# A change to a kernel

A Trainium2 kernel in raw Bass. Each change is traced through the code before it is run; then its result is given, and at the end why.

## The inputs

The reference program's inputs, by name, type and shape:

~~~text
x: float32 [16, 100, 256]
ctx_768: float32 [16, 361, 192]
mask_BxS2_bf1: bool [16, 361]
L0_attn_Wqkv: float32 [768, 256]
L0_attn_bqkv: float32 [768]
L0_attn_Wr: float32 [257, 16]
L0_attn_br: float32 [257]
L0_xattn_W_Q: float32 [256, 256]
L0_xattn_W_K: float32 [192, 256]
L0_xattn_W_V: float32 [192, 256]
L0_xattn_W_O: float32 [256, 256]
L0_xattn_ln_lat_g: float32 [256]
L0_xattn_ln_lat_b: float32 [256]
L0_xattn_ln_in_g: float32 [192]
L0_xattn_ln_in_b: float32 [192]
L0_ffn_U1: float32 [256, 64]
L0_ffn_V1: float32 [64, 1024]
L0_ffn_b1: float32 [1024]
L0_ffn_U2: float32 [1024, 64]
L0_ffn_V2: float32 [64, 256]
L0_ffn_b2: float32 [256]
L1_attn_qkv_w: float32 [768, 256]
L1_attn_qkv_b: float32 [768]
L1_attn_out_w: float32 [256, 256]
L1_attn_out_b: float32 [256]
L1_xattn_Wq: float32 [256, 256]
L1_xattn_Wk: float32 [192, 256]
L1_xattn_Wv: float32 [192, 256]
L1_xattn_Wo: float32 [256, 256]
L1_ffn_router_w: float32 [8, 256]
L1_ffn_router_b: float32 [8]
L1_ffn_w_up: float32 [8, 512, 256]
L1_ffn_w_down: float32 [8, 256, 512]
L1_ffn_shared_w_up: float32 [1, 512, 256]
L1_ffn_shared_w_down: float32 [1, 256, 512]
~~~

## The kernel

This version passes the check below. Parts that the changes do not touch are left out, as marked.

~~~python
from contextlib import ExitStack
import concourse.bass as bass
from concourse import mybir
from concourse.alu_op_type import AluOpType as ALU
ACT = mybir.ActivationFunctionType
AX = mybir.AxisListType.X
F32, BF16, U8 = mybir.dt.float32, mybir.dt.bfloat16, mybir.dt.uint8
F32R = mybir.dt.float32r
B, T, D = 16, 100, 256
S, DC = 361, 192
G = 4
GT = G * T
C = D // 128
CK = DC // 2
JT = [(0, 128), (128, 128), (256, S - 256)]
FF, RANK = 1024, 64
E, F = 8, 512
NE = E + 1
FC = F // 128
# ... lines 20 to 29 left out
USES = {
    "pk0": dict(X0=1, S0=3, P1=3, X1=1, C1=1 + 9, X2=1, F2=1, X3=1, S3=3, P4=4, X4=1, C4=1 + 4, X5=1, M5=1),
    "pk1": dict(X0=1, S0=1, X1=1, C1=1, X2=1, X3=1, S3=1, X4=1, C4=1, X5=1, M5=E),
    "pa": dict(S0=G + 7 + 32 + 1, C1=32 + 3, F2=4, S3=G + 16 + 3, C4=64 + 3, M5=1 + 2 + 4),
    "pb": dict(S0=6 + 16, C1=24, F2=8, S3=16, C4=48, M5=NE * FC),
# ... lines 35 to 38 left out
def nth(ring, phase, i):
    before = 0
    for name, uses in USES[ring].items():
        if name == phase:
            assert i < uses, (ring, phase, i)
            return before + i + 1
        before += uses
    raise KeyError(phase)
# ... lines 47 to 79 left out
CROSS_TAIL = [("out", 0), ("out", 1), ("out", 2), ("norm", 0)]
PACKED = [("wq1", 128, [C, D]), ("wk1", CK, [2, D]), ("wv1", CK, [2, D]), ("wo1", 128, [C, D]), ("lat_gb", 128, [4]), ("in_gb", CK, [4]),
          ("u1", 128, [C, 128]), ("v1", 128, [FF]), ("u2", 128, [FF // 128, 128]), ("v2", 128, [D]), ("b1c", 128, [FF // 128]),
          ("wqkv3", 128, [C, 3 * D]), ("bqk3", 128, [4]), ("wo3", 128, [C, D]),
          ("wq4", 128, [C, D]), ("wk4", CK, [2, D]), ("wv4", CK, [2, D]), ("wo4", 128, [C, D]), ("rw", 128, [C, E])]
# ... lines 85 to 89 left out
class Self:
    heads, scale, hgs, keys, tiles, lead = 16, 0.25, 4, T, [(0, T)], 2
    def __init__(self, phase, relative, steps, last, tail, then):
        self.p, self.relative, self.steps, self.last, self.tail, self.then = phase, relative, steps, last, tail, then
class Cross:
    keys, tiles, relative, last, tail, then = S, JT, False, {}, CROSS_TAIL, None
# ... lines 96 to 102 left out
def beside(L, b, hg, slot):
# ... lines 104 to 118 left out
    if b == G - 1:
        found += [(name, i, L.then, 0) for name, i in L.last.get((hg, slot), [])]
    return found
def tail_of(L):
    return [(name, i, L, G - 1) if name in ("out", "norm") else (name, i, L.then, 1) for name, i in L.tail]
# ... lines 124 to 150 left out
def decoder(nc, a, out):
    with ExitStack() as ctx:
        def sb(name, shape, dt=F32):
            return ctx.enter_context(nc.sbuf_tensor(name, shape, dt))
        def sb_both(name, shape):
            with nc.sbuf_tensor(name, shape, F32) as plain:
                pass
            return plain, sb(name + "_r", shape, F32R)
        def sem(name):
            return ctx.enter_context(nc.semaphore(name))
        packed = sb("packed", [128, sum(size(shape) for _, _, shape in PACKED)])
        w, at = {}, 0
        for name, parts, shape in PACKED:
            view = packed[0:parts, at:at + size(shape)]
            if len(shape) == 2:
                view = view.rearrange("p (c n) -> p c n", c=shape[0])
            w[name] = view
            at += size(shape)
        lat_gb, in_gb = w["lat_gb"], w["in_gb"]
        u1, v1, u2, v2, b1c, rw = (w[k] for k in ("u1", "v1", "u2", "v2", "b1c", "rw"))
        wqkv = {0: sb("wqkv0", [128, C, 3 * D]), 3: w["wqkv3"]}
        bqk = {0: sb("bqk0", [128, 4]), 3: w["bqk3"]}
        bv = {0: sb("bv0", [T, D]), 3: sb("bv3", [T, D])}
        wq, wk, wv = ({li: w[f"{k}{li}"] for li in (1, 4)} for k in ("wq", "wk", "wv"))
        wo = {li: w[f"wo{li}"] for li in (1, 3, 4)}
# ... lines 176 to 182 stand in the diff
        negones = sb("negones", [T, 128], BF16)
        ones32 = sb("ones32", [128, 32])
        neghalf = sb("neghalf", [128, 4])
        alibi = sb("alibi", [T, 16, T], BF16)
        wstack = sb("wstack", [NSTACK + 3, NR], BF16)
        rowmask = sb("rowmask", [T, B * S], U8)
        colmask = sb("colmask", [128, 3, B], U8)
        experts, experts_r = sb_both("experts", [128, WSLOTS, 2048])
        x = sb("x", [T, G, D])
        z = sb("z", [T, G, D])
        xT = sb("xT", [128, C, GT])
        qT = sb("qT", [128, C, GT])
        kT = sb("kT", [128, C, GT])
        kTb = sb("kTb", [128, C, GT], BF16)
        v16 = sb("v16", [T, G, 16, 32])
        qbd, qbd_r = sb_both("qbd", [128, 2, 16 * T])
        qbdb = sb("qbdb", [128, 2, 16 * T + HALO], BF16)
        shift = sb("shift", [T, 2, 16])
        dshift = sb("dshift", [T, 4, 4 * T], BF16)
        pT = sb("pT", [128, 3, 3, 4 * T])
        oT = sb("oT", [128, 4, T])
        rec = sb("rec", [T, 16])
        o = sb("o", [T, D])
        onT = sb("onT", [128, C, T])
        y = sb("y", [T, 2, D])
        bn6, bn6_cx = sb("bn6", [128, 4, 6]), sb("bn6_cx", [128, 3, 6])
        mv = sb("mv", [128, 4, 3, 2])
        vare = sb("vare", [128, 4, 3])
        rstd = sb("rstd", [128, 4, 3])
        UNION = 51200
        union, union_r = sb_both("union", [128, UNION // 4])
        def region(start, parts, shape, dt):
            size, n = (2 if dt == BF16 else 4), 1
            for s in shape:
                n *= s
            assert start % 4 == 0 and start + n * size <= UNION
            v = (union_r if dt == F32R else union)[0:parts, start // 4:(start + n * size) // 4]
            if dt == BF16:
                v = v.bitcast(dt)
            if len(shape) > 1:
                names = "abcd"[:len(shape)]
                v = v.rearrange(f"p ({' '.join(names)}) -> p {' '.join(names)}",
                                **{k: s for k, s in zip(names, shape)})
            return v
        pos = region(0, T, [16 * G, T], F32)
        qstack = region(25600, NSTACK + 3, [16, GT], BF16)
        s0 = qbd[0:T].rearrange("p s (h t) -> p s h t", h=16)
        k_rest = region(0, 128, [C, S], F32)
        k_low = region(2888, 128, [2, C, S], BF16)
        q4stack = qbd[:].rearrange("p s n -> p (s n)").bitcast(BF16).rearrange("p (h t) -> p h t", h=16)
        k4stack = experts[:].rearrange("p s n -> p (s n)").bitcast(BF16)[:, 0:2 * 16 * (S + 1)].rearrange("p (s h k) -> p s h k", s=2, h=16)
        k0stack = experts[:].rearrange("p s n -> p (s n)").bitcast(BF16)[:, 0:16 * GT].rearrange("p (h t) -> p h t", h=16)
        kxT = region(0, 128, [2, C, S], F32)
        kxTb = region(5776, 128, [2, C, S + 1], BF16)
        vx = region(8672, 128, [2, 3, 512], F32)
        cT = region(20960, CK, [2, 2, S], F32)
        cx = region(42496, 128, [2, 3, DC], F32)
        rowbias = region(26736, T, [2, S], F32)
        colbias = region(29624, 128, [2, 4], F32)
        hid = region(29696, 128, [8, GT], F32)
# ... lines 243 to 253 stand in the diff
        pieces = pT[:, 0].rearrange("p a n -> p (a n)").bitcast(BF16).rearrange("p (s c t) -> p s c t", s=3, c=C)
        rest = pT[:, 1, 0:C, :]
        k0_pieces = pT[:, 2].rearrange("p a n -> p (a n)").bitcast(BF16).rearrange("p (s c t) -> p s c t", s=3, c=C)
        k0_dram = nc.dram_tensor("k0_pieces", (3, D, GT), BF16).ap()
        kp_dram = nc.dram_tensor("k_pieces", (2, 3, D, S), BF16).ap()
        qp_dram = nc.dram_tensor("q_pieces", (3, D, GT), BF16).ap()
        banks = {r: [ctx.enter_context(nc.psum_tensor(f"{r}_{i}", [128, 512], F32)) for i in range(n)]
                 for r, n in DEPTH.items()}
        def bank(ring, n):
            return banks[ring][(n - 1) % DEPTH[ring]]
        w_const, w_self0, w_packed = sem("w_const"), sem("w_self0"), sem("w_packed")
        w_self3, w_cross4, w_router = sem("w_self3"), sem("w_cross4"), sem("w_router")
        made = sem("made")
        x_in, y_out = sem("x_in"), sem("y_out")
        group_sems = []
        def gsem(name):
            s = sem(name)
            group_sems.append(s)
            return s
        full = {r: gsem(f"{r}_full") for r in DEPTH}
        done = {r: gsem(f"{r}_done") for r in DEPTH}
        pv_done = gsem("pv_done")
        cx_in = [gsem("cx_in0"), gsem("cx_in1")]
        cT_in = [gsem("cT_in0"), gsem("cT_in1")]
        pieces_out, qstack_in = gsem("pieces_out"), gsem("qstack_in")
# ... lines 279 to 285 stand in the diff
        q_high, q_mid = gsem("q_high"), gsem("q_mid")
        q_rest = gsem("q_rest")
        k0_made, k0_out, k0_in = gsem("k0_made"), gsem("k0_out"), gsem("k0_in")
        k_high, k_mid = gsem("k_high"), gsem("k_mid")
        k_split = gsem("k_split")
        k_out, k4_in = gsem("k_out"), [gsem("k4_in0"), gsem("k4_in1")]
        q4_in = [gsem("q4_in0"), gsem("q4_in1")]
        kTb_made = gsem("kTb_made")
        qbdb_made = gsem("qbdb_made")
        qbd_made = gsem("qbd_made")
        dshift_made = gsem("dshift_made")
        var_made = gsem("var_made")
        rstd_made = gsem("rstd_made")
        ln_done = gsem("ln_done")
        z_made = gsem("z_made")
        cz_made = gsem("cz_made")
        bias_made = gsem("bias_made")
        gated = gsem("gated")
        logit_made, exp_made = gsem("logit_made"), gsem("exp_made")
        comb_made = gsem("comb_made")
        vx_ones = gsem("vx_ones")
        dve_step, pool_step = gsem("dve_step"), gsem("pool_step")
        LN = {"S0": 0, "C1": 4, "F2": 8, "S3": 12, "C4": 16, "M5": 20}
        asked = [("S0", 0), ("z", 0), ("S0", 1), ("cx", 0), ("z", 1), ("S0", 2), ("cx", 1), ("z", 2), ("S0", 3), ("z", 3)]
        asked += [("cx", 2), ("cx", 3)] + [("C1", b) for b in range(G)]
        for ph in ("F2", "S3", "C4", "M5"):
# ... lines 312 to 345 left out
        def wait_half_used(engine, k):
# ... lines 347 to 349 left out
            else:
                engine.wait_ge(full["pb"], nth("pb", "M5", e * FC + FC - 1))
# ... lines 352 to 362 left out
        with nc.Block() as block:
# ... lines 364 to 375 left out
            def _(act):
# ... lines 377 to 384 left out
                act.dma_start(sele[:], a["sele"]).then_inc(w_router, 16)
                act.dma_start(rb[:], a["rb"].partition_broadcast(T)).then_inc(w_router, 16)
            @block.vector
            def _(dve):
# ... lines 389 to 406 left out
                nc.vector.tensor_tensor(r, table, hb, ALU.subtract).then_inc(made, 1)
# ... lines 408 to 410 left out
                nc.vector.tensor_tensor(r2, r, mb, ALU.subtract).then_inc(made, 1)
# ... lines 412 to 420 left out
        with nc.Fori(0, B // G, 1) as g:
            with nc.Block() as block:
                @block.sync
                def _(sync):
# ... lines 425 to 453 left out
                    for b in range(G):
# ... lines 455 to 466 left out
                        if b == 1:
# ... lines 468 to 471 left out
                            for part, (t0, t1) in enumerate(((0, T), (T, GT))):
# ... lines 473 to 480 left out
                    for b in range(G):
                        sync.wait_ge(ln_done, LN["M5"] + b + 1)
                        sync.dma_start(out[bass.ds(g * G + b, 1)].rearrange("a t d -> (a t) d"), x[:, b, :]).then_inc(y_out, 16)
                @block.tensor
                def _(pe):
                    mm = nc.tensor.matmul
                    def claim(ring, n):
                        if n > DEPTH[ring]:
                            pe.wait_ge(done[ring], n - DEPTH[ring])
                        return bank(ring, n)
                    def transpose_x(ph, src, ready, counts, batches):
                        for b in batches:
                            pe.wait_ge(ready, counts[b])
                            for c, ring in enumerate(("pk0", "pk1")):
                                n = nth(ring, ph, 0)
                                p = claim(ring, n) if b == 0 else bank(ring, n)
# ... lines 497 to 502 left out
                    def project_T(ring, n, w, col):
                        p = claim(ring, n)
                        for k in range(C):
                            last = mm(p[:, 0:GT], w[:, k, col:col + 128], xT[:, k, :], start=(k == 0), stop=(k == C - 1))
                        last.then_inc(full[ring], 1)
                    def self_project(li, L):
# ... lines 509 to 512 left out
                        for i in range(G):
                            n = v_fill(L, i)
                            p = claim("pa", n)
                            for k in range(C):
                                last = mm(p[0:T, 0:D], xT[:, k, i * T:(i + 1) * T], wqkv[li][:, k, 2 * D:3 * D], start=(k == 0), stop=(k == C - 1))
                            last.then_inc(full["pa"], 1)
                    def positions():
                        pe.wait_ge(qstack_in, 16 * len(PIECES))
                        pe.wait_ge(pool_step, 1)
                        for k in range(13):
# ... lines 523 to 525 left out
                            for i in range(8 * k, min(8 * k + 8, T)):
                                u = i - 8 * k
                                rhs = qstack.rearrange("r h (b t) -> r h b t", b=G)[:, :, :, i]
                                last = mm(p[:, 64 * u:64 * u + 64], wstack[:, REL0 - i:REL0 - i + 128], rhs, start=True, stop=True)
# ... lines 530 to 546 left out
                    def keys(L, b, i):
# ... lines 548 to 552 left out
                        for k in range(2):
                            last = mm(p[:, 0:S], wk_l[:, k, i * 128:(i + 1) * 128], cT[:, b % 2, k, :], start=(k == 0), stop=(k == 1))
                        last.then_inc(full["pk0"], 1)
                    def values(L, b, i):
# ... lines 557 to 560 left out
                        for k in range(2):
                            last = mm(p[0:J, 0:D], cT[:, b % 2, k, j0:j0 + J], wv_l[:, k, :], start=(k == 0), stop=(k == 1))
# ... lines 563 to 565 left out
                    def content(b, hg):
                        p = claim("pa", pa_content(b, hg))
                        for u in range(4):
                            h = 4 * hg + u
                            last = mm(p[0:T, u * T:(u + 1) * T], k0stack[0:NSTACK, h, b * T:(b + 1) * T], qstack[0:NSTACK, h, b * T:(b + 1) * T], start=True, stop=True)
                        last.then_inc(full["pa"], 1)
                    def rows(L, b, hg):
# ... lines 573 to 583 left out
                        mm(p[:, 0:4 * T], identb[0:T, :], alibi[:, 4 * hg:4 * hg + 4, :].rearrange("p h t -> p (h t)"), start=True, stop=True)
                        for u in range(4):
                            h = 4 * hg + u
                            last = mm(p[:, u * T:(u + 1) * T], qbdb[:, s, h * T:h * T + 128], kTb[:, h // 8, b * T:(b + 1) * T],
                                      start=False, stop=True, skip_group_check=True)
                        last.then_inc(full["pa"], 1)
                    def head(L, b, h):
# ... lines 591 to 595 left out
                        mm(claim("pa", pa_max(L, b, h))[:, 0:S], qbdb[:, b % 2, h * T:h * T + 128], kxTb[:, b % 2, h // (L.heads // C), 0:S],
                           start=True, stop=True).then_inc(full["pa"], 1)
                    def exp_scores(L, b, hg, j):
# ... lines 599 to 603 left out
                        if L.relative:
                            mm(p, ident[0:T, 0:T], s0[:, s, 4 * hg:4 * hg + 4, :].rearrange("p h t -> p (h t)"), start=True, stop=False)
                        elif L is CROSS4:
# ... lines 607 to 612 left out
                            mm(p, negones[:, 0:J], dshift[:, d % 4, :], start=True, stop=True)
                            for u in range(4):
                                h = 4 * hg + u
                                last = mm(p[:, u * T:(u + 1) * T], k4stack[0:NSTACK, s, h, j0:j0 + J], q4stack[0:NSTACK, h, b * T:(b + 1) * T],
# ... lines 617 to 619 left out
                        else:
                            chunk = 4 * hg // (L.heads // C)
                            k = kT[:, chunk, b * T:(b + 1) * T] if isinstance(L, Self) else kxT[:, s, chunk, j0:j0 + J]
                            mm(p, k, qbd[:, s, hg * 4 * T:(hg + 1) * 4 * T], start=True, stop=False)
                            if isinstance(L, Self):
                                mm(p, identb[0:T, 0:T], alibi[:, 4 * hg:4 * hg + 4, :].rearrange("p h t -> p (h t)"), start=False, stop=False)
                        if j == 0:
                            pe.wait_ge(dshift_made, d + 1)
                        mm(p, negones[:, 0:J], dshift[:, d % 4, :], start=False, stop=True).then_inc(full["pb"], 1)
                    def times_v(L, b, hg, j):
                        d = hg_of(L, b, hg)
                        slot, p = d % 3, bank("po", 1)
# ... lines 632 to 641 left out
                        for u in range(4):
# ... lines 643 to 647 left out
                            last = mm(p[32 * u:32 * u + 32, hg * T:(hg + 1) * T], v, pT[0:J, slot, j, u * T:(u + 1) * T],
                                      start=(j == 0), stop=(j == last_tile), skip_group_check=True)
                        if L is CROSS1:
                            for u in range(4):
                                last = mm(p[32 * u:32 * u + 32, (2 + hg) * T:(3 + hg) * T], ones32[0:J, :], pT[0:J, slot, j, u * T:(u + 1) * T],
# ... lines 653 to 655 left out
                    def epilogue(L, li, b, part):
# ... lines 657 to 672 left out
                        else:
# ... lines 674 to 676 left out
                            for c in range(C):
                                last = mm(p[0:T, 0:D], onT[:, c, :], wo[li][:, c, :], start=(c == 0), stop=(c == C - 1))
# ... lines 679 to 741 left out
                    for i in range(NF + LAG):
                        if i < NF:
                            n = nth("pb", "F2", i)
                            mm(claim("pb", n)[:, 0:GT], v1[:, i * 128:(i + 1) * 128], ptok, start=True, stop=True).then_inc(full["pb"], 1)
                        if i >= LAG:
# ... lines 747 to 750 left out
                            last = mm(bank("po", 1)[:, 0:GT], u2[:, f, :], hid[:, f, :], start=(f == 0), stop=(f == NF - 1))
                    last.then_inc(full["po"], 1)
                    pe.wait_ge(done["po"], n_po)
                    for b in range(G):
                        p = claim("pa", nth("pa", "F2", b))
                        mm(p[0:T, 0:D], qtok[:, b * T:(b + 1) * T], v2[:], start=True, stop=True).then_inc(full["pa"], 1)
# ... lines 757 to 769 left out
                    n = nth("pa", "M5", 0)
                    p = claim("pa", n)
                    for b in range(G):
                        for k in range(C):
                            last = mm(p[0:T, b * E:(b + 1) * E], xT[:, k, b * T:(b + 1) * T], rw[:, k, :], start=(k == 0), stop=(k == C - 1))
                    last.then_inc(full["pa"], 1)
                    pe.wait_ge(x_lo, 1)
                    yb = [claim("pa", nth("pa", "M5", 1 + i)) for i in range(C)]
                    chunks = NE * FC
                    for i in range(chunks + LAG):
                        if i < chunks:
                            e, f = divmod(i, FC)
                            if f == 0:
                                pe.wait_ge(half_lo, 2 * e + 1)
                            p = claim("pb", nth("pb", "M5", i))
                            steps = [(w.rearrange("p (c f) -> p c f", c=C)[:, c, f * 128:(f + 1) * 128], x_parts[:, x, c, :])
                                     for x, w in three_products(half_parts(2 * e)) for c in range(C)]
                            for k, (w, xs) in enumerate(steps):
                                last = mm(p[:, 0:GT], w, xs, start=(k == 0), stop=(k == len(steps) - 1))
                            last.then_inc(full["pb"], 1)
                        if i >= LAG:
                            u = i - LAG
                            e, f = divmod(u, FC)
                            pe.wait_ge(hid_lo_made, u + 1)
                            if f == 0:
                                pe.wait_ge(half_lo, 2 * e + 2)
                            h_parts = [hid_hi[:, u % 4, :], hid_lo[:, u % 4, :]]
                            steps = [(w.rearrange("p (f d) -> p f d", f=FC)[:, f, :], h_parts[x]) for x, w in three_products(half_parts(2 * e + 1))]
                            for k, (w, hs) in enumerate(steps):
                                for c in range(C):
                                    last = mm(yb[c][:, 0:GT], w[:, c * 128:(c + 1) * 128], hs, start=(u == 0 and k == 0), stop=(u == chunks - 1 and k == 2))
                                    if u == chunks - 1 and k == 2:
                                        last.then_inc(full["pa"], 1)
                            if f == FC - 1 and e + WSLOTS < NE:
                                last.then_inc(down_used, 1)
                        if i == FC:
                            pe.wait_ge(comb_made, 1)
                            p = claim("pk0", nth("pk0", "M5", 0))
                            for b in range(G):
                                last = nc.tensor.transpose(p[0:E, b * T:(b + 1) * T], comb[:, 11, b, :], ident[0:T, 0:T])
                            last.then_inc(full["pk0"], 1)
# ... lines 811 to 821 stand in the diff
                        p = claim("pa", nth("pa", "M5", 1 + C + b))
                        for c in range(C):
                            last = nc.tensor.transpose(p[0:T, c * 128:(c + 1) * 128], yT[:, c, b * T:(b + 1) * T], ident[:, :])
                        last.then_inc(full["pa"], 1)
                @block.scalar
                def _(act):
                    fn = nc.scalar.activation
                    def copy_xT(ph):
                        n = nth("pk0", ph, 0)
                        act.wait_ge(full["pk0"], n)
                        fn(xT[:, 0, :], bank("pk0", n)[:, 0:GT], ACT.Copy).then_inc(done["pk0"], 1)
                    def project_q(L):
                        for c in range(C):
                            ring, n = q_fill(L, c)
                            act.wait_ge(full[ring], n)
                            if L is CROSS4:
                                fn(pieces[:, 0, c, :], bank(ring, n)[:, 0:GT], ACT.Copy).then_inc(q_high, 1)
                            fn(qT[:, c, :], bank(ring, n)[:, 0:GT], ACT.Copy).then_inc(done[ring], 1)
                        if L is CROSS4:
                            act.wait_ge(q_rest, 1)
                            fn(pieces[:, 1], rest[:], ACT.Copy).then_inc(q_mid, 1)
                    def self_project(li, L):
                        for i in range(2 * C):
# ... lines 845 to 847 left out
                            fn(dst, bank(ring, n)[:, 0:GT], ACT.Identity, bias=bqk[li][:, i:i + 1]).then_inc(done[ring], 1)
                    def do(steps):
                        for name, i, M, bb in steps:
                            if name == "turn":
                                n = kv_fill(M, bb, "pk0", 0)
                                act.wait_ge(full["pk0"], n)
                                fn(cT[:, bb % 2, 0, :], bank("pk0", n)[0:CK, 0:S], ACT.Identity, bias=in_gb[:, 2:3], scale=in_gb[:, 0:1]).then_inc(done["pk0"], 1)
                            elif name == "keys" and M is CROSS4:
# ... lines 856 to 859 left out
                                fn(kxTb[:, bb % 2, i, 0:S], bank("pk0", n)[:, 0:S], ACT.Copy).then_inc(k_high, 1)
                            elif name == "values":
# ... lines 862 to 864 left out
                                src = bank("pk1", n)[0:J, 0:D]
                                if M is CROSS1:
                                    fn(vx[0:J, bb % 2, i, 0:D], src, ACT.Copy).then_inc(done["pk1"], 1)
                                else:
                                    act.wait_ge(vx_ones, 1)
                                    fn(vx[0:J, bb % 2, i, :].rearrange("p (h d) -> p h d", h=16)[:, :, 0:16], src.rearrange("p (h d) -> p h d", h=16),
                                       ACT.Copy).then_inc(done["pk1"], 1)
                            elif name == "split":
                                act.wait_ge(done["pk0"], kv_fill(M, bb, "pk0", i))
                                fn(k_low[:, 0, i, :], k_rest[:, i, :], ACT.Copy).then_inc(k_mid, 1)
                            elif name == "keys":
                                n = kv_fill(M, bb, "pk0", (1 if M is CROSS1 else 0) + i)
                                act.wait_ge(full["pk0"], n)
                                fn(kxT[:, bb % 2, i, :], bank("pk0", n)[:, 0:S], ACT.Copy).then_inc(done["pk0"], 1)
                    def attention(L):
                        for u in range(G * L.hgs):
# ... lines 881 to 884 left out
                            for j, (j0, J) in enumerate(L.tiles):
                                n = pb_exp(L, b, hg, j)
                                act.wait_ge(full["pb"], n)
                                src, dst = bank("pb", n)[0:J, 0:4 * T], pT[0:J, d % 3, j, :]
                                scale = 1.0 if L.relative else L.scale
                                if L is CROSS4:
                                    if hg == 0 and j == 0:
                                        act.wait_ge(bias_made, 3 * b + 3)
                                    fn(dst, src, ACT.Exp, bias=colbias[0:J, b % 2, j:j + 1], scale=scale).then_inc(done["pb"], 1)
                                else:
                                    fn(dst, src, ACT.Exp, scale=scale).then_inc(done["pb"], 1)
# ... lines 896 to 901 left out
                    def heads_out(L, b):
                        act.wait_ge(pv_done, hg_of(L, b, L.hgs - 1) + 1)
                        fn(oT[:].rearrange("p h t -> p (h t)"), bank("po", 1)[:, 0:4 * T], ACT.Copy).then_inc(done["po"], 1)
                    def half_high(k):
# ... lines 906 to 908 left out
                        fn(half_parts(k)[0], half(k), ACT.Copy).then_inc(half_hi, 1)
# ... lines 910 to 912 left out
                    for k in range(1, 13, 2):
                        n = nth("pb", "S0", k // 2)
                        act.wait_ge(full["pb"], n)
                        fn(pos[:, :, 8 * k:8 * k + 8], bank("pb", n)[0:T, :].rearrange("p (i m) -> p m i", i=8), ACT.Copy).then_inc(done["pb"], 1)
# ... lines 917 to 920 left out
                    fn(xT[:, 0, :], bank("pk0", n)[:, 0:GT], ACT.Identity, bias=lat_gb[:, 2:3], scale=lat_gb[:, 0:1]).then_inc(done["pk0"], 1)
# ... lines 922 to 927 left out
                    fn(ptok, bank("pk0", n)[:, 0:GT], ACT.Copy).then_inc(done["pk0"], 1)
                    for i in range(FF // 128):
                        n = nth("pb", "F2", i)
                        act.wait_ge(full["pb"], n)
                        fn(hid[:, i, :], bank("pb", n)[:, 0:GT], ACT.Gelu_apprx_tanh, bias=b1c[:, i:i + 1]).then_inc(done["pb"], 1)
                    act.wait_ge(full["po"], 1)
                    fn(qtok, bank("po", 1)[:, 0:GT], ACT.Identity, bias=one64[:]).then_inc(done["po"], 1)
                    copy_xT("X3")
                    act.wait_ge(w_self3, 48)
                    self_project(3, SELF3)
                    attention(SELF3)
                    copy_xT("X4")
                    project_q(CROSS4)
                    attention(CROSS4)
                    half_high(0)
                    copy_xT("X5")
                    act.wait_ge(done["pk1"], nth("pk1", "X5", 0))
                    act.wait_ge(done["pk0"], nth("pk0", "X5", 0))
                    fn(x_parts[:, 0], xT[:], ACT.Copy).then_inc(x_hi, 1)
                    half_high(1)
                    act.wait_ge(logit_made, 1)
                    fn(comb[:, 2, :, :].rearrange("p b e -> p (b e)"), comb[:, 1, :, :].rearrange("p b e -> p (b e)"), ACT.Exp).then_inc(exp_made, 1)
                    for k in range(2, 4):
                        half_high(k)
                    for i in range(NE * FC + 1):
                        if i < NE * FC:
# ... lines 954 to 960 stand in the diff
                        if i > 0:
                            if i - 1 < FC:
                                act.wait_ge(done["pb"], nth("pb", "M5", i - 1))
                            else:
                                act.wait_ge(gated, i - FC)
                            fn(hid_hi[:, (i - 1) % 4, :], hid[:, (i - 1) % 4, :], ACT.Copy).then_inc(hid_hi_made, 1)
                        if i % FC in (1, 3) and i // FC + 2 <= NE:
                            k = 2 * (i // FC + 1) + (i % FC == 3)
                            if k >= 4:
                                half_high(k)
                @block.gpsimd
                def _(pool):
                    steps = [0]
                    def block_diagonal(L, b):
                        for c in range(C):
                            ins = nc.gpsimd.tensor_tensor(*q_operands(L, b, c, qbd), ALU.mult)
                        ins.then_inc(qbd_made, 1)
                    def q_bf16(L, b):
                        if b > 1:
                            pool.wait_ge(full["pa"], pa_max(L, b - 2, L.heads - 1))
                        else:
# ... lines 982 to 1056 left out
                    for k in range(2 * NE):
                        pool.wait_ge(half_hi, k + 1)
                        nc.gpsimd.tensor_tensor(half_parts(k)[1], half(k), half_parts(k)[0].bitcast(F32), ALU.subtract).then_inc(half_lo, 1)
                    for b in range(G):
                        inverse_std("M5", b)
                @block.vector
                def _(dve):
                    v = nc.vector
                    steps = [0]
                    def then(ins):
                        ins.then_inc(dve_step, 1)
                        steps[0] += 1
                        dve.wait_ge(dve_step, steps[0])
                    def copy_xT(ph):
                        n = nth("pk1", ph, 0)
                        dve.wait_ge(full["pk1"], n)
                        v.tensor_copy(xT[:, 1, :], bank("pk1", n)[:, 0:GT]).then_inc(done["pk1"], 1)
                    def moments(src, what, b):
                        r = ASK[(what, b)]
                        then(v.bn_stats(bn6[0:T, r % 4, :], src))
                        v.bn_aggr(mv[0:T, r % 4, 0, :], bn6[0:T, r % 4, :]).then_inc(var_made, 1)
                    def normalised(dst, src, what, b, signal):
                        r = ASK[(what, b)]
                        dve.wait_ge(rstd_made, r + 1)
                        v.tensor_scalar(dst, src, mv[0:T, r % 4, 0, 0:1], rstd[0:T, r % 4, 0:1], ALU.subtract, ALU.mult).then_inc(signal, 1)
                    def split(src, c, ring, n, dst, made):
                        dve.wait_ge(done[ring], n)
                        then(v.tensor_copy(dst[:, 0, c], src[:, c]))
                        then(v.tensor_tensor(rest[:, c], src[:, c], dst[:, 0, c], ALU.subtract))
                        then(v.tensor_copy(dst[:, 1, c], rest[:, c]))
                        v.tensor_tensor(dst[:, 2, c], rest[:, c], dst[:, 1, c], ALU.subtract).then_inc(made, 1)
                    def add_x(src, b, ring_n=None, ring=None, residual=None):
                        ins = v.tensor_tensor(y[:, b % 2, :], src, (x if residual is None else residual)[:, b, :], ALU.add)
                        if ring_n is None:
                            then(ins)
# ... lines 1092 to 1094 left out
                    def sums_and_norms(ph, first):
                        for b in range(G + 1):
                            if b < G:
# ... lines 1098 to 1101 left out
                                add_x(bank("pa", n)[0:T, 0:D], b, n, "pa")
# ... lines 1103 to 1105 left out
                    def self_values(li, L):
                        for b in range(G):
                            n = v_fill(L, b)
                            dve.wait_ge(full["pa"], n)
                            v.tensor_tensor(v16[:, b, :, 0:16], bank("pa", n)[0:T, 0:D].rearrange("p (h d) -> p h d", h=16),
                                            bv[li][:].rearrange("p (h d) -> p h d", h=16), ALU.add).then_inc(done["pa"], 1)
                    def context_stats(b):
# ... lines 1113 to 1116 left out
                        then(ins)
# ... lines 1118 to 1120 left out
                    def context_normalised(b):
                        s, r = b % 2, ASK[("cx", b)]
                        dve.wait_ge(rstd_made, r + 1)
                        for j, (j0, J) in enumerate(JT):
                            ins = v.tensor_scalar(cx[0:J, s, j, :], cx[0:J, s, j, :], mv[0:J, r % 4, j, 0:1], rstd[0:J, r % 4, j:j + 1], ALU.subtract, ALU.mult)
                        ins.then_inc(cz_made, 1)
                    def turned(L, b):
                        n = kv_fill(L, b, "pk1", 0)
                        dve.wait_ge(full["pk1"], n)
                        v.tensor_scalar(cT[:, b % 2, 1, :], bank("pk1", n)[0:CK, 0:S], in_gb[:, 1:2], in_gb[:, 3:4], ALU.mult, ALU.add).then_inc(done["pk1"], 1)
# ... lines 1131 to 1133 left out
                    def mask_bias(b, batch):
                        row = rowmask[:, bass.ds(batch * S, S)]
                        v.tensor_scalar(rowbias[:, b % 2, :], row, 1.0, BIG, ALU.subtract, ALU.mult).then_inc(bias_made, 1)
                        for P, j0, j1 in ((128, 0, 2), (S - 256, 2, 3)):
                            col = colmask[0:P, j0:j1, bass.ds(batch, 1)].rearrange("p j a -> p (j a)")
                            v.tensor_scalar(colbias[0:P, b % 2, j0:j1], col, 1.0, BIG * CROSS4.scale, ALU.subtract, ALU.mult).then_inc(bias_made, 1)
# ... lines 1140 to 1145 left out
                    def block_diagonal(L, b):
                        for c in range(C):
                            ring, n = q_fill(L, c)
                            dve.wait_ge(done[ring], n)
                            ins = v.tensor_tensor(*q_operands(L, b, c, qbd), ALU.mult)
                        ins.then_inc(qbd_made, 1)
                    def content(b, hg):
                        n = pa_content(b, hg)
                        dve.wait_ge(full["pa"], n)
                        v.scalar_tensor_tensor(
                            out=s0[:, b % 2, 4 * hg:4 * hg + 4, :], in0=bank("pa", n)[0:T, 0:4 * T].rearrange("p (h t) -> p h t", h=4), scalar=SELF0.scale,
# ... lines 1157 to 1161 left out
                    def row_maxima(L, b, hg):
# ... lines 1163 to 1166 left out
                        v.tensor_reduce(shift[:, b % 2, 4 * hg:4 * hg + 4], bank("pa", n)[0:T, 0:4 * T].rearrange("p (h t) -> p h t", h=4), AX, ALU.max).then_inc(done["pa"], 1)
                    def head_maxima(L, b, h):
# ... lines 1169 to 1174 left out
                        src, dst = bank("pa", n)[0:T, 0:S], shift[:, b % 2, h:h + 1]
# ... lines 1176 to 1179 left out
                    def epilogue(L, b, part):
                        if part == 0:
                            ring, n = out_fill(L, b, 0)
                            dve.wait_ge(full[ring], n)
                            p = bank(ring, n)[0:T, :]
# ... lines 1185 to 1191 left out
                            then(v.reciprocal(rec[:, 0:H], sums))
# ... lines 1193 to 1199 left out
                        elif part == 1:
                            ring, n = out_fill(L, b, 1)
                            dve.wait_ge(full[ring], n)
                            v.tensor_copy(onT[:].rearrange("p c t -> p (c t)"), bank(ring, n)[:, 0:C * T]).then_inc(done[ring], 1)
                        else:
                            ring, n = out_fill(L, b, 2)
                            dve.wait_ge(full[ring], n)
                            add_x(bank(ring, n)[0:T, 0:D], b, n, ring)
                            if L is SELF3:
                                then(v.tensor_tensor(y[:, b % 2, :], y[:, b % 2, :], bo3[:], ALU.add))
                            moments(y[:, b % 2, :], L.p, b)
                    def do(steps):
                        for name, i, M, bb in steps:
                            if name == "turn":
                                turned(M, bb)
                            elif name == "keys" and M is CROSS4:
                                dve.wait_ge(k_high, 2 * bb + i + 1)
                                n = kv_fill(M, bb, "pk0", i)
                                v.tensor_tensor(k_rest[:, i, :], bank("pk0", n)[:, 0:S], kxTb[:, bb % 2, i, 0:S], ALU.subtract).then_inc(done["pk0"], 1)
                            elif name == "split":
                                dve.wait_ge(k_mid, 2 * bb + i + 1)
                                v.tensor_tensor(k_low[:, 1, i, :], k_rest[:, i, :], k_low[:, 0, i, :], ALU.subtract).then_inc(k_split, 1)
# ... lines 1222 to 1248 left out
                    def attention(L):
                        if L is CROSS4:
# ... lines 1251 to 1255 left out
                            v.tensor_tensor(rest[:], qT[:], pieces[:, 0], ALU.subtract).then_inc(q_rest, 1)
                            q_bf16(L, 0, [1])
                            dve.wait_ge(q_mid, 1)
                            v.tensor_tensor(pieces[:, 2], rest[:], pieces[:, 1], ALU.subtract).then_inc(pieces_made, 1)
# ... lines 1260 to 1310 left out
                    for k in range(0, 13, 2):
# ... lines 1312 to 1314 left out
                        v.tensor_copy(pos[:, :, 8 * k:8 * k + w], bank("pa", n)[0:T, 0:64 * w].rearrange("p (i m) -> p m i", i=w)).then_inc(done["pa"], 1)
# ... lines 1316 to 1320 left out
                    dve.wait_ge(full["pk1"], n)
                    v.tensor_scalar(xT[:, 1, :], bank("pk1", n)[:, 0:GT], lat_gb[:, 1:2], lat_gb[:, 3:4], ALU.mult, ALU.add).then_inc(done["pk1"], 1)
                    attention(CROSS1)
                    copy_xT("X2")
                    sums_and_norms("F2", 0)
                    copy_xT("X3")
                    dve.wait_ge(w_self3, 48)
                    dve.wait_ge(done["pk0"], k_fill(SELF3, C - 1))
                    v.tensor_copy(kTb[:], kT[:]).then_inc(kTb_made, 1)
                    self_values(3, SELF3)
                    attention(SELF3)
                    dve.wait_ge(w_cross4, 48)
                    mask_bias(0, g * G)
                    copy_xT("X4")
                    attention(CROSS4)
                    copy_xT("X5")
                    dve.wait_ge(done["pk0"], nth("pk0", "X5", 0))
                    dve.wait_ge(done["pk1"], nth("pk1", "X5", 0))
                    dve.wait_ge(pv_done, hg_of(CROSS4, G - 1, 3) + 1)
                    dve.wait_ge(x_hi, 1)
                    v.tensor_tensor(x_parts[:, 1], xT[:], x_parts[:, 0].bitcast(F32), ALU.subtract).then_inc(x_lo, 1)
# ... lines 1342 to 1347 stand in the diff
                    v.tensor_tensor(c[0], bank("pa", n)[0:T, 0:G * E].rearrange("p (b e) -> p b e", b=G),
                                    rb[:].unsqueeze(1).broadcast_to([T, G, E]), ALU.add).then_inc(done["pa"], 1)
                    dve.wait_ge(done["pa"], n)
                    top = comb[:, 10, :, :].rearrange("p b e -> p (b e)")
                    then(v.tensor_reduce(top[:, 0:4], c[0], AX, ALU.max))
                    v.tensor_tensor(c[1], c[0], over_e(top[:, 0:4]), ALU.subtract).then_inc(logit_made, 1)
                    dve.wait_ge(exp_made, 1)
                    ranks = rank8[:].unsqueeze(1).broadcast_to([T, G, E])
                    def pick_first(src, dst, t):
                        then(v.tensor_reduce(top[:, t:t + 4], src, AX, ALU.max))
                        then(v.tensor_tensor(c[8], src, over_e(top[:, t:t + 4]), ALU.is_equal))
                        then(v.tensor_tensor(c[9], c[8], ranks, ALU.mult))
                        then(v.tensor_reduce(top[:, t + 4:t + 8], c[9], AX, ALU.max))
                        then(v.tensor_tensor(dst, c[9], over_e(top[:, t + 4:t + 8]), ALU.is_equal))
                    pick_first(c[2], c[3], 4)
                    then(v.scalar_tensor_tensor(out=c[4], in0=c[3], scalar=-2.0, in1=c[2], op0=ALU.mult, op1=ALU.add))
                    pick_first(c[4], c[5], 12)
                    then(v.tensor_tensor(c[6], c[3], c[5], ALU.add))
# ... lines 1366 to 1374 stand in the diff
                                dve.wait_ge(full["pk1"], nth("pk1", "M5", e))
                            dve.wait_ge(done["pb"], nth("pb", "M5", i))
                            v.tensor_tensor(hid[:, i % 4, :], hid[:, i % 4, :], bank("pk1", 1)[:, 0:GT], ALU.mult).then_inc(gated, 1)
                        if i > 0:
                            h = hid[:, (i - 1) % 4, :]
                            dve.wait_ge(hid_hi_made, i)
                            v.tensor_tensor(hid_lo[:, (i - 1) % 4, :], h, hid_hi[:, (i - 1) % 4, :].bitcast(F32), ALU.subtract).then_inc(hid_lo_made, 1)
                    for i in range(C):
                        n = nth("pa", "M5", 1 + i)
                        dve.wait_ge(full["pa"], n)
                        v.tensor_copy(yT[:, i, :], bank("pa", n)[:, 0:GT]).then_inc(done["pa"], 1)
                    sums_and_norms("M5", 1 + C)
            nums = [s.num for s in group_sems]
            assert max(nums) - min(nums) == len(nums) - 1
            nc.gpsimd.sem_clear(range(min(nums), max(nums) + 1))
            nc.all_engine_barrier()
        nc.sync.wait_ge(y_out, 16 * B + 1)
        nc.sync.wait_ge(x_in, 16 * (B // G + 1))
def kernel(**inputs):
    import numpy as np
    import ml_dtypes
    import concourse.bacc as bacc
    from concourse.bass_utils import run_bass_kernel_spmd
    i = {k: np.asarray(v) for k, v in inputs.items()}
# ... lines 1399 to 1402 left out
    def padded(w, r, c):
        out = np.zeros((r, c), w.dtype)
# ... lines 1405 to 1413 left out
    a["wr_stack"] = np.vstack([i["L0_attn_Wr"].T] * len(PIECES) + [i["L0_attn_br"][None]] * 3)
# ... lines 1415 to 1419 left out
    a["lat_gb"] = np.hstack([col(i["L0_xattn_ln_lat_g"], 2), col(i["L0_xattn_ln_lat_b"], 2)])
    a["in_gb"] = np.hstack([col(i["L0_xattn_ln_in_g"], 2), col(i["L0_xattn_ln_in_b"], 2)])
    a["u1"] = rows(padded(i["L0_ffn_U1"], D, 128), C)
    a["v1"] = padded(i["L0_ffn_V1"], 128, FF)
    a["u2"] = rows(padded(i["L0_ffn_U2"], FF, 128), FF // 128)
    a["v2"] = padded(np.vstack([i["L0_ffn_V2"], i["L0_ffn_b2"][None]]), 128, D)
    a["b1c"] = col(i["L0_ffn_b1"], FF // 128)
    a["rw"], a["rb"] = rows(i["L1_ffn_router_w"].T, C), i["L1_ffn_router_b"]
    up = np.concatenate([i["L1_ffn_shared_w_up"], i["L1_ffn_w_up"]])
    down = np.concatenate([i["L1_ffn_shared_w_down"], i["L1_ffn_w_down"]])
    a["experts"] = np.concatenate([
        up.transpose(0, 2, 1).reshape(NE, C, 128, F).transpose(0, 2, 1, 3).reshape(NE, 128, C * F),
        down.transpose(0, 2, 1).reshape(NE, FC, 128, D).transpose(0, 2, 1, 3).reshape(NE, 128, FC * D)], axis=2)
    a["mask"] = i["mask_BxS2_bf1"].view(np.uint8)
    a["maskT"] = a["mask"].T
    packed = [padded(a.pop(name).reshape(parts, -1), 128, size(shape)) for name, parts, shape in PACKED]
    a["packed"] = np.hstack(packed)
    f32 = np.float32
    p = np.arange(128)
    a["ident"] = np.eye(128, dtype=f32)
    a["mask16"] = (p[:, None] // 16 == np.arange(8)).astype(f32)
    a["mask32"] = (p[:, None] // 32 == np.arange(4)).astype(f32)
# ... lines 1442 to 1448 stand in the diff
    a["alibi"] = (-4.0 * dist[:, None, :] * slopes[None, :, None]).astype(ml_dtypes.bfloat16)
    pick = np.zeros((NSTACK + 3, 3), f32)
    for s, w in enumerate(WPIECES):
        pick[16 * s:16 * s + 16, w] = 1
    pick[NSTACK:] = np.eye(3)
    a["w_pick"] = pick
    nc = bacc.Bacc("TRN2", target_bir_lowering=False, num_devices=1)
    arrays, aps = {}, {}
    for k, v in a.items():
        v = np.ascontiguousarray(v)
        arrays[f"in_{k}"] = v
        aps[k] = nc.dram_tensor(f"in_{k}", v.shape, mybir.dt.from_np(v.dtype), kind="ExternalInput").ap()
    out = nc.dram_tensor("out", (B, T, D), F32, kind="ExternalOutput").ap()
    decoder(nc, aps, out)
    r = run_bass_kernel_spmd(nc, [arrays], core_ids=[0])
    return r.results[0]["out"]
~~~

## The check

Each version is built for the chip and then run in the instruction-level simulator with its race detector on. The run must end, and the outputs must be finite and agree with the reference within bounds. A version can fail by a data race, a semaphore race, a deadlock, NaN or inf, wrong values, a read of memory that it has not written, or a refusal by the build. The simulator fills memory that was never written with NaN and refuses most reads of bytes that still belong to an earlier tile.

## Change 1, to the kernel above

~~~diff
--- before.py
+++ after.py
@@ -176,7 +176,7 @@
         bo3 = sb("bo3", [T, D])
         one64, rb = sb("one64", [128, 1]), sb("rb", [T, E])
         rank8 = sb("rank8", [T, E])
-        sele = sb("sele", [128, E, 128])
+        sele, sele_r = sb("sele", [128, E, 128], BF16), sb("sele_r", [128, E, 128], F32R)
         ident = sb("ident", [128, 128])
         identb = sb("identb", [128, 128], BF16)
         mask16, mask32 = sb("mask16", [128, 8]), sb("mask32", [128, 4])
@@ -243,11 +243,11 @@
         ptok = region(0, 128, [GT], F32)
         qtok = region(1600, 128, [GT], F32)
         comb = region(0, T, [12, G, E], F32)
-        ctop = region(1536, 128, [GT], F32)
         yT = region(3200, 128, [C, GT], F32)
         wh_slots = [region(6400, 128, [2, 1024], F32R), region(14592, 128, [2, 1024], F32R),
                     qbd_r[:].rearrange("p s n -> p (s n)")[:, 0:2048].rearrange("p (a n) -> p a n", a=2)]
         x_parts = region(22784, 128, [2, C, GT], F32R)
+        gate_parts = region(42496, 128, [2, GT], F32R)
         hid_hi = region(36096, 128, [4, GT], F32R)
         hid_lo = region(29696, 128, [4, GT], F32R)
         masked = region(29696, T, [DEPTH["pa"], S], F32)
@@ -279,7 +279,9 @@
         half_in = [gsem(f"half_in{i}") for i in range(2 * WSLOTS)]
         down_used = gsem("down_used")
         half_hi, half_lo = gsem("half_hi"), gsem("half_lo")
+        sele_made = gsem("sele_made")
         x_hi, x_lo = gsem("x_hi"), gsem("x_lo")
+        gates_hi = gsem("gates_hi")
         hid_hi_made = gsem("hid_hi_made")
         hid_lo_made = gsem("hid_lo_made")
         pieces_made = gsem("pieces_made")
@@ -811,11 +813,15 @@
                             pe.wait_ge(done["pk0"], nth("pk0", "M5", 0))
                         if i % FC == 0 and 0 < i < chunks:
                             e = i // FC - 1
+                            if e == 0:
+                                pe.wait_ge(sele_made, 1)
                             if e > 0:
                                 pe.wait_ge(gated, FC * e)
                             else:
                                 pe.wait_ge(done["pk1"], nth("pk1", "X5", 0))
-                            mm(bank("pk1", 1)[:, 0:GT], sele[:, e, :], ctop, start=True, stop=True).then_inc(full["pk1"], 1)
+                            for k in range(2):
+                                last = mm(bank("pk1", 1)[:, 0:GT], sele_r[:, e, :], gate_parts[:, k, :], start=(k == 0), stop=(k == 1))
+                            last.then_inc(full["pk1"], 1)
                     for i in range(C):
                         pe.wait_ge(done["pa"], nth("pa", "M5", 1 + i))
                     for b in range(G):
@@ -954,7 +960,7 @@
                             if i == FC + 1:
                                 n = nth("pk0", "M5", 0)
                                 act.wait_ge(full["pk0"], n)
-                                fn(ctop[0:E, :], bank("pk0", n)[0:E, 0:GT], ACT.Copy).then_inc(done["pk0"], 1)
+                                fn(gate_parts[0:E, 0, :], bank("pk0", n)[0:E, 0:GT], ACT.Copy).then_inc(gates_hi, 1)
                             n = nth("pb", "M5", i)
                             act.wait_ge(full["pb"], n)
                             fn(hid[:, i % 4, :], bank("pb", n)[:, 0:GT], ACT.Silu).then_inc(done["pb"], 1)
@@ -1342,6 +1348,7 @@
                     n = nth("pa", "M5", 0)
                     dve.wait_ge(full["pa"], n)
                     dve.wait_ge(w_router, 32)
+                    v.tensor_copy(sele_r[:], sele[:]).then_inc(sele_made, 1)
                     c = [comb[:, i, :, :] for i in range(12)]
                     def over_e(ap):
                         return ap.unsqueeze(2).broadcast_to([T, G, E])
@@ -1366,9 +1373,13 @@
                     then(v.tensor_tensor(c[7], c[6], c[2], ALU.mult))
                     then(v.tensor_reduce(top[:, 20:24], c[7], AX, ALU.add))
                     then(v.reciprocal(top[:, 24:28], top[:, 20:24]))
-                    then(v.memset(ctop[:, :], 0.0))
+                    then(v.tensor_copy(gate_parts.rearrange("p a t -> p (a t)"), sele[:].rearrange("p e n -> p (e n)")[:, 0:2 * GT]))
                     v.tensor_tensor(c[11], c[7], over_e(top[:, 24:28]), ALU.mult).then_inc(comb_made, 1)
                     for i in range(NE * FC + 1):
+                        if i == FC:
+                            n = nth("pk0", "M5", 0)
+                            dve.wait_ge(gates_hi, 1)
+                            v.tensor_tensor(gate_parts[0:E, 1, :], bank("pk0", n)[0:E, 0:GT], gate_parts[0:E, 0, :].bitcast(F32), ALU.subtract).then_inc(done["pk0"], 1)
                         if FC <= i < NE * FC:
                             e = i // FC - 1
                             if i % FC == 0:
@@ -1442,7 +1453,7 @@
     a["one64"] = (p[:, None] == RANK).astype(f32)
     a["neghalf"] = np.full((128, 4), -0.5, f32)
     a["rank8"] = np.tile(np.arange(E, 0, -1, dtype=f32), (T, 1))
-    a["sele"] = np.repeat((p[:, None] == np.arange(E)).astype(f32)[:, :, None], 128, axis=2)
+    a["sele"] = np.repeat((p[:, None] == np.arange(E)).astype(ml_dtypes.bfloat16)[:, :, None], 128, axis=2)
     t = np.arange(T)
     dist = np.abs(t[:, None] - t[None])
     slopes = 0.5 ** np.arange(16)
~~~

### Trace

1. The hunks, in order.
 - `sele` becomes BF16 [128, 8, 128], and `sele_r`, F32R of the same shape, is added.
 - `ctop` goes; `gate_parts` is added at union byte 42496, F32R [2, 400].
 - `sele_made` and `gates_hi` are new group semaphores.
 - PE waits `sele_made` at e == 0 and does two matmuls into `bank("pk1", 1)`.
 - ACT at i == FC + 1 writes `gate_parts[0:E, 0]` and increments `gates_hi`, no longer `done["pk0"]`.
 - DVE copies `sele` to `sele_r` each group.
 - DVE initialises `gate_parts` from `sele`, then at i == FC writes part 1 and increments `done["pk0"]`.
 - The host array `sele` becomes bfloat16.

2. Space. `sele` took 4096 bytes per partition; it now takes 2048 + 4096, which is 2048 more. The visible sum, with WSLOTS = 3 (`k4stack` needs 23168 bytes and `experts` gives 8192 per slot):
 - packed 8740 floats = 34960; wqkv0 and bqk0 6160; bv0, bv3 and bo3 3072; one64, rb and rank8 68.
 - ident, identb and masks 816; negones, ones32 and neghalf 400; alibi 3200; rowmask and colmask 5824; experts 24576.
 - x and z 8192; xT, qT, kT and kTb 11200; v16 8192; qbd 12800; qbdb 6400 plus the halo; shift and dshift 3328; pT 14400.
 - oT, rec, o, onT and y 5536; statistics 360; union 51200.
 
 That is 200684, plus about 600 for `wstack` and the halo (NR and HALO are left out), so about 201300. With 6144 for both `sele` tensors it is about 207400, against about 208 KiB. Roughly 5.5 KB remains, and alignment of some fifty tensors costs well under that. Four expert slots would already have put the old version near 213.5 KB, so three is the count that fits it.

3. Does `gate_parts` share bytes with something live? It covers 42496 to 42496 + 2*400*4 = 45696. In M5, `hid_hi` is 36096 to 42496, `hid_lo` 29696 to 36096, `x_parts` 22784 to 29184, the `wh_slots` 6400 to 22784, `yT` 3200 to 6400 and `comb` 0 to 1536. `hid` from F2 ends at 42496. The only overlap is `cx` (42496 to 47104). The list `asked` has `cx` four times, all before C1; CROSS4 shows its input through `cT`. DVE waits on PE fills such as X5 on pk1, long after the transposes of `cx`. The next group's `cx` loads come after the end of the block and `all_engine_barrier()`. The loads themselves are in left-out lines, but `cx_in` is a group semaphore cleared at that boundary.

4. Who writes `sele` before DVE reads it? `act.dma_start(sele[:], ...)` and the `rb` load each add 16 to `w_router`, and DVE has `dve.wait_ge(w_router, 32)` just above the new copy. All 32 means both have landed, which agrees with the full-count rule of the Trainium skill's DMA page. Host dtype and tile dtype are both bf16, so this HWDGE transfer does not cast. `ml_dtypes` is imported.

5. Initialisation of `gate_parts`. The source is columns 0 to 799 of the 1024 in `sele`, all loaded. Partition p holds a one only at e == p with p < 8, so partitions 8 to 127 receive zeros in both parts. Partitions 0 to 7 get ones in places; are these overwritten before PE reads? Part 0 columns 0 to 399 are written by ACT over `[0:E]`, part 1 by DVE over `[0:E]`. Both cover all 400 columns, so none of the ones survives.

6. Order of those writes. The init sits in `then(...)`, so DVE waits for its completion before the op that increments `comb_made`. PE waits `comb_made` 1, transposes, increments `full["pk0"]`; ACT waits on that before writing part 0. DVE waits `gates_hi` 1 before reading part 0 and the pk0 bank. ACT's PSUM read is complete by then, so the two engines do not meet in the bank.

7. Can the new DVE wait at i == 4 close a cycle? PE at i = 4 issues up-chunk 4, then the down-chunk u = 4 - LAG behind `hid_lo_made` u + 1, then the transposes, then waits `done["pk0"]`. ACT at i = 4 needs pb chunk 4 (already issued) and its own `done["pb"]` 3; the `gated` branch is not taken. At i = 5 it does the gate copy first, needing only `full["pk0"]`. DVE at i = 4 has finished iterations 0 to 3, so `hid_lo_made` is 3. With LAG = 1 PE would need 4 and the ring would close; LAG is left out. However, the old DVE iteration 4 already waited `full["pk1"]`, which PE issues after that same down-chunk, before making the fourth `hid_lo`. LAG = 1 would have hung the passing version, so LAG is at least 2 and PE needs at most 3.

8. After that: DVE subtracts, `done["pk0"]` reaches the M5 count, PE passes, passes `sele_made` 1 (set well before `comb_made`), issues both matmuls, and `full["pk1"]` releases DVE in the same iteration 4. DVE then makes `gated` 1 and `hid_lo_made` 4. ACT at i = 5 waits pb chunk 5, which PE issues on its next trip, then `gated` 1. The chain moves. Middle trip i = 20: e = 4, PE waits `gated` 16, given by DVE chunks 4 to 19. Last fill i = 32: e = 7 waits `gated` 28. Eight fills match `M5=E`.

9. Semaphore counts. `done["pk0"]` still gets exactly one increment in M5, now by DVE; its previous one, X5, was waited for by DVE itself. `gates_hi` and `sele_made` reach 1 per group and are cleared in the group range. Both `gsem` calls sit in the contiguous run, so `max - min == len - 1` still holds.

10. Does PE see every byte? `done["pk0"]` covers DVE part 1; ACT's part 0 precedes it through `gates_hi`; zero rows precede through `comb_made`. `sele_r` is covered by `sele_made`. Rewriting `sele_r` in the next group comes after the barrier that follows PE's last read.

11. Operand legality. Both matmul operands are F32R, with 128 stationary columns and 400 moving, 1600 bytes within a 2 KiB bank. Flags are start at k = 0 and stop at k = 1, so part 1 adds onto part 0; the Trainium skill's PSUM page gives that behaviour. The DVE subtract has one PSUM and one SBUF input, both starting at partition 0. Its form, with `.bitcast(F32)` on the high part and an F32R output, is the one `x_parts` uses.

12. Values. `sele_r` holds exact zeros and ones. The gate is its rounded high part plus the rounded remainder, so the error left is far below that of a single rounded part; the products pick one row each. Finite and close to the old full fp32 result.

13. Weighing: no fault found. The riskiest access is DVE's wait at i == FC, since it now stands between PE and ACT; the existing wait on `full["pk1"]` in the same iteration shows the lag is sufficient. The riskiest bytes, partitions 0 to 7 of `gate_parts`, are closed by `gates_hi` and `done["pk0"]`. Remaining doubt lies in the space margin and left-out constants. The forecast is a pass.

Verdict before the run: it passes the check (chance of passing: 88 in 100).

### Result

The version passed the check.

## Why change 1 passed

A near version read memory that it had not written, or went out of bounds:

~~~text
RuntimeError: Attempt to read data for sbuf tensor union (id: 53) accessed memory that's potentially conflicting with
  - union_r (line 154, 
~~~

From that version to this one:

~~~diff
--- before.py
+++ after.py
@@ -177,5 +177,5 @@
         one64, rb = sb("one64", [128, 1]), sb("rb", [T, E])
         rank8 = sb("rank8", [T, E])
-        sele, sele_r = sb_both("sele", [128, E, 128])
+        sele, sele_r = sb("sele", [128, E, 128], BF16), sb("sele_r", [128, E, 128], F32R)
         ident = sb("ident", [128, 128])
         identb = sb("identb", [128, 128], BF16)
@@ -248,5 +248,5 @@
                     qbd_r[:].rearrange("p s n -> p (s n)")[:, 0:2048].rearrange("p (a n) -> p a n", a=2)]
         x_parts = region(22784, 128, [2, C, GT], F32R)
-        gates, gate_parts = region(42496, 128, [2, GT], F32), region(42496, 128, [2, GT], F32R)
+        gate_parts = region(42496, 128, [2, GT], F32R)
         hid_hi = region(36096, 128, [4, GT], F32R)
         hid_lo = region(29696, 128, [4, GT], F32R)
@@ -1374,5 +1374,5 @@
                     then(v.tensor_reduce(top[:, 20:24], c[7], AX, ALU.add))
                     then(v.reciprocal(top[:, 24:28], top[:, 20:24]))
-                    then(v.memset(gates[:, :, :], 0.0))
+                    then(v.tensor_copy(gate_parts.rearrange("p a t -> p (a t)"), sele[:].rearrange("p e n -> p (e n)")[:, 0:2 * GT]))
                     v.tensor_tensor(c[11], c[7], over_e(top[:, 24:28]), ALU.mult).then_inc(comb_made, 1)
                     for i in range(NE * FC + 1):
@@ -1380,5 +1380,5 @@
                             n = nth("pk0", "M5", 0)
                             dve.wait_ge(gates_hi, 1)
-                            v.tensor_tensor(gate_parts[0:E, 1, :], bank("pk0", n)[0:E, 0:GT], gates[0:E, 0, :], ALU.subtract).then_inc(done["pk0"], 1)
+                            v.tensor_tensor(gate_parts[0:E, 1, :], bank("pk0", n)[0:E, 0:GT], gate_parts[0:E, 0, :].bitcast(F32), ALU.subtract).then_inc(done["pk0"], 1)
                         if FC <= i < NE * FC:
                             e = i // FC - 1
@@ -1454,5 +1454,5 @@
     a["neghalf"] = np.full((128, 4), -0.5, f32)
     a["rank8"] = np.tile(np.arange(E, 0, -1, dtype=f32), (T, 1))
-    a["sele"] = np.repeat((p[:, None] == np.arange(E)).astype(f32)[:, :, None], 128, axis=2)
+    a["sele"] = np.repeat((p[:, None] == np.arange(E)).astype(ml_dtypes.bfloat16)[:, :, None], 128, axis=2)
     t = np.arange(T)
     dist = np.abs(t[:, None] - t[None])
~~~

The easiest place to break is the name under which the gate bytes are used. `union` and `union_r` are two tensors over one memory (`sb_both` frees the plain one and allocates the other in its place), and `region` picks `union_r` only for F32R.

In this version every access to the gate values goes through `gate_parts`, hence `union_r` (`cx`, in `union`, has the same bytes earlier in the group): the DVE initialisation, ACT's write of part 0, DVE's read `gate_parts[0:E, 0, :].bitcast(F32)`, its write of part 1, and the matmul. `bitcast` changes the type but keeps the tensor.

The near version had a second view, `gates`, in `union`. ACT wrote part 0 as `gate_parts`, then DVE read it as `gates[0:E, 0, :]`. The message refuses a read of `union` that conflicts with `union_r`. It is cut off before the instruction, so that read is the likely one. Its `memset` through `gates` likely left partitions 8 to 127 to be read under the other name by the matmul, but PE comes to that only after `done["pk0"]`, which the refused instruction increments.

The deciding rule comes from the message and the check's statement about bytes of an earlier tile. No skill page has it. Order is kept separately by `comb_made`, `gates_hi` and `done["pk0"]`. How either version behaves on a chip is not run.

The trace in hindsight. The forecast was right, but no step asks under which of the two tensor names the gate bytes are written and read, the point on which the near version failed. Step 11 comes closest, quoting `.bitcast(F32)` only as a form that `x_parts` uses. Steps 5 to 8 close coverage, order and the possible cycle soundly.

Step 5 is false in "Partitions 0 to 7 get ones in places": columns 0 to 799 reach only e = 0 to 6, so partition 7 gets zeros. The conclusion stands, since both parts of all eight rows are overwritten.

Step 2 rests on left-out `NR`, `HALO` and `WSLOTS` and on a guess about alignment; the result settles that the build fits. It also settles the left-out `LAG`, which step 7 bounded by argument.

To carry over. When an F32 and an F32R tensor are laid over the same bytes, check for each new buffer that every write and read, initialisation included, goes through the same underlying tensor, with `bitcast` where a read needs the other type.
